# A change to a kernel

A Trainium2 kernel in raw Bass. Each change is traced through the code before it is run; then its result is given, and at the end why.

## The inputs

The reference program's inputs, by name, type and shape:

~~~text
r_bottom_output: float32 [2048, 128]
ids: int32 [2048, 26]
tbl_0: float32 [1250, 128]
tbl_1: float32 [12500, 128]
tbl_2: float32 [1250, 128]
tbl_3: float32 [12500, 128]
tbl_4: float32 [125000, 128]
tbl_5: float32 [1250, 128]
tbl_6: float32 [1000, 128]
tbl_7: float32 [1250, 128]
tbl_8: float32 [12500, 128]
tbl_9: float32 [1250, 128]
tbl_10: float32 [12500, 128]
tbl_11: float32 [12500, 128]
tbl_12: float32 [1250, 128]
tbl_13: float32 [12500, 128]
tbl_14: float32 [1000, 128]
tbl_15: float32 [12500, 128]
tbl_16: float32 [12500, 128]
tbl_17: float32 [1000, 128]
tbl_18: float32 [1250, 128]
tbl_19: float32 [1250, 128]
tbl_20: float32 [1000, 128]
tbl_21: float32 [1000, 128]
tbl_22: float32 [1250, 128]
tbl_23: float32 [1250, 128]
tbl_24: float32 [1250, 128]
tbl_25: float32 [1250, 128]
W_top1: float32 [479, 512]
b_top1: float32 [512]
W_top2: float32 [512, 256]
b_top2: float32 [256]
W_top3: float32 [256, 1]
~~~

## The kernel

This version passes the check below.

~~~python
import concourse.bass as bass
from concourse import mybir
from contextlib import ExitStack
P = 128
BATCH = 2048
TILES = BATCH // P
D = 128
TABLES = 26
SLOTS = TABLES + 1
PAD = 32
GRP = P // 4
NG = SLOTS - 1
N1, N2 = 512, 256
C1 = N1 // P
PAIRS = SLOTS * (SLOTS - 1) // 2
HALF = SLOTS // 2
CHUNKS = [min(P, PAIRS - P * c) for c in range(-(-PAIRS // P))]
ROUND = 4
GROUPS_PER_STEP = 8
GRAM_STEPS = GRP // GROUPS_PER_STEP
PAIR = 2 * P
PARTS = 3
def pair_row(f, g):
    return f * SLOTS - f * (f + 1) // 2 + g - f - 1
def w1_pieces():
    runs = [(SLOTS * max(0, f - HALF) + f, SLOTS, HALF - max(0, f - HALF), pair_row(f, HALF + 1 + max(0, f - HALF)))
            for f in range(SLOTS - 1)]
    runs += [(SLOTS * r + HALF + 1 + r, 1, HALF - r, pair_row(r, r + 1)) for r in range(HALF)]
    pieces = []
    for at, pitch, count, row in runs:
        for c in range(len(CHUNKS)):
            inside = [k for k in range(count) if P * c <= at + pitch * k < P * (c + 1)]
            if inside:
                pieces.append((c, at + pitch * inside[0] - P * c, pitch, len(inside), row + inside[0]))
    return pieces
def rounds_of(slots):
    runs = []
    for k in slots:
        if runs and runs[-1][-1] == k - 1 and len(runs[-1]) < ROUND:
            runs[-1].append(k)
        else:
            runs.append([k])
    rounds = []
    for run in runs:
        if rounds and sum(map(len, rounds[-1])) + len(run) <= ROUND:
            rounds[-1].append(run)
        else:
            rounds.append([run])
    return rounds
def build(nc, bottom, ids, tables, w1, b1, w2, b2, w3, out):
    fp32, bf16, fp16, i16 = mybir.dt.float32, mybir.dt.bfloat16, mybir.dt.float16, mybir.dt.int16
    ALU = mybir.AluOpType
    ACT = mybir.ActivationFunctionType
    hot_rows = min(tbl.shape[0] for tbl in tables)
    hot = [f for f in range(TABLES) if tables[f].shape[0] == hot_rows]
    HOT = len(hot)
    HC = -(-hot_rows // P)
    HP = hot_rows // HC
    assert HC * HP == hot_rows and hot_rows <= 2048
    hot_slots = rounds_of([1 + f for f in hot])
    rounds = rounds_of([k for k in range(SLOTS) if k - 1 not in hot])
    ROUNDS = len(rounds)
    COLUMNS = SLOTS - HOT
    per_bank = ((ROUNDS + 1) // 2, ROUNDS // 2)
    first_column = [sum(len(run) for rnd in rounds[:r] for run in rnd) for r in range(ROUNDS)]
    hot_buffer = [u % 2 if u < HOT - 1 or HOT % 2 == 0 else 2 for u in range(HOT)]
    bottom_v = bottom.rearrange("(p t) d -> p t d", t=TILES)
    ids_v = ids.rearrange("(p t) f -> p t f", t=TILES)
    with ExitStack() as ctx:
        def sb(name, shape, dt=fp32):
            return ctx.enter_context(nc.sbuf_tensor(name, shape, dt))
        def ps(name, shape, dt=fp32):
            return ctx.enter_context(nc.psum_tensor(name, shape, dt))
        def sem(name):
            return ctx.enter_context(nc.semaphore(name))
        ident = sb("ident", [P, P])
        ident_bf = sb("ident_bf", [P, P], bf16)
        ident_fp16 = sb("ident_fp16", [P, P], fp16)
        ids_all = sb("ids_all", [P, TILES, TABLES], mybir.dt.int32)
        ids_hot = sb("ids_hot", [P, HOT, TILES], fp16)
        ids_wide = sb("ids_wide", [P, HOT, BATCH], fp16)
        row_number = sb("row_number", [P, HC], fp16)
        row_wide = sb("row_wide", [P, HC, PAIR], fp16)
        tab = [sb(f"tab{k}", [HP, HC * D]) for k in range(2)]
        tab_parts = sb("tab_parts", [HP, HOT, PARTS, HC * D], bf16)
        onehot = [sb(f"onehot{k}", [HP, HC, PAIR], bf16) for k in range(max(hot_buffer) + 1)]
        hotT = sb("hotT", [P, HOT, BATCH])
        idx = [sb(f"idx{s}", [P, TABLES], mybir.dt.int32) for s in range(2)]
        X = [sb(f"X{s}", [P, COLUMNS, D]) for s in range(2)]
        XT = [sb(f"XT{s}", [P, P, PAD]) for s in range(2)]
        gram_sb = sb("gram_sb", [P, NG, GRP])
        Z = sb("Z", [P, NG, PAD])
        folded = sb("folded", [P, HALF, SLOTS])
        low_mask = sb("low_mask", [P, HALF, HALF])
        ZT = sb("ZT", [P, len(CHUNKS), P])
        bottomT = [sb(f"bottomT{s}", [P, P]) for s in range(2)]
        bottomT16 = [b[:].bitcast(i16).rearrange("d (p h) -> d h p", h=2) for b in bottomT]
        XT16 = [x[:].rearrange("d p f -> d (p f)").bitcast(i16).rearrange("d (p c) -> d p c", p=P) for x in XT]
        w1_sb = sb("w1_sb", [P, len(CHUNKS) + 1, N1])
        w2_sb = sb("w2_sb", [P, C1, N2])
        b1_sb = sb("b1_sb", [P, C1])
        b2_sb = sb("b2_sb", [P, N2])
        w3_sb = sb("w3_sb", [P, N2])
        h1 = sb("h1", [P, N1])
        h1T = sb("h1T", [P, C1, P])
        h2 = sb("h2", [P, N2])
        prod = sb("prod", [P, N2])
        ysum = sb("ysum", [P, 1])
        y = sb("y", [P, TILES])
        xt_ps = [ps(f"xt_ps{k}", [P, 2 * ROUND, P], bf16) for k in range(2)]
        gram_ps = ps("gram_ps", [P, 2, 512])
        hot_ps = ps("hot_ps", [P, PAIR])
        t_ps = ps("t_ps", [P, C1, P])
        h_ps = ps("h_ps", [P, N1])
        ids_in = [sem(f"ids_in{s}") for s in range(2)]
        bottom_in = [sem(f"bottom_in{s}") for s in range(2)]
        gathered = [[sem(f"gathered{s}_{r}") for r in range(ROUNDS)] for s in range(2)]
        mask_ones = sem("mask_ones")
        mask_ready = sem("mask_ready")
        folded_high = sem("folded_high")
        folded_all = sem("folded_all")
        bottomt_moved = sem("bottomt_moved")
        ident_zero = sem("ident_zero")
        ident_ready = sem("ident_ready")
        pads_zero = sem("pads_zero")
        w1_in = sem("w1_in")
        w2_in = sem("w2_in")
        vecs_in = sem("vecs_in")
        xt_full = [sem(f"xt_full{k}") for k in range(2)]
        xt_moved = [sem(f"xt_moved{k}") for k in range(2)]
        gram_full = sem("gram_full")
        gram_dve = sem("gram_dve")
        gram_act = sem("gram_act")
        z_ready = sem("z_ready")
        zt_full = sem("zt_full")
        zt_moved = sem("zt_moved")
        h1_full = sem("h1_full")
        h1_moved = sem("h1_moved")
        h1t_full = sem("h1t_full")
        h1t_moved = sem("h1t_moved")
        h2_full = sem("h2_full")
        h2_moved = sem("h2_moved")
        prod_done = sem("prod_done")
        y_ready = sem("y_ready")
        y_out = sem("y_out")
        all_ids_in = sem("all_ids_in")
        ids_hot_ready = sem("ids_hot_ready")
        idents_cast = sem("idents_cast")
        rows_counted = sem("rows_counted")
        rows_wide = sem("rows_wide")
        tab_in = [sem(f"tab_in{k}") for k in range(2)]
        tab_cast = sem("tab_cast")
        tab_rest = sem("tab_rest")
        wide_full = sem("wide_full")
        wide_moved = sem("wide_moved")
        onehot_ready = sem("onehot_ready")
        hot_full = sem("hot_full")
        hot_moved = sem("hot_moved")
        hot_steps = sem("hot_steps")
        hot_placed = sem("hot_placed")
        load_steps = sem("load_steps")
        gather_steps = sem("gather_steps")
        fold_steps = sem("fold_steps")
        block = ctx.enter_context(nc.Block())
        def slots_of(r):
            return [k for run in rounds[r] for k in run]
        def tables_of(r):
            return [k - 1 for k in slots_of(r) if k > 0]
        moves = [sum(len(rounds[r]) for r in range(k, ROUNDS, 2)) for k in range(2)]
        hot_moves, u0 = [], 0
        for rnd in hot_slots:
            for run in rnd:
                hot_moves.append((u0, run))
                u0 += len(run)
        def moves_before(r):
            return sum(len(rounds[q]) for q in range(r % 2, r, 2))
        def wait(eng, s, value):
            if not (isinstance(value, int) and value <= 0):
                eng.wait_ge(s, value)
        def pipeline(eng, step):
            last = TILES // 2 - 1
            step(0, 0, 0, False, True)
            step(1, 0, 1, True, True)
            with eng.Fori(1, last) as n:
                step(2 * n, n, 0, True, True)
                step(2 * n + 1, n, 1, True, True)
            step(2 * last, last, 0, True, False)
            step(2 * last + 1, last, 1, True, False)
        @block.sync
        def _(sp):
            def load_tile(t, s):
                wait(sp, xt_full[1], per_bank[1] * (t - 1))
                sp.sem_inc(load_steps, 1)
                sp.dma_start(idx[s][:], ids_v[:, t, :]).then_inc(ids_in[s], 16)
                sp.dma_start(X[s][:, 0, :], bottom_v[:, t, :]).then_inc(bottom_in[s], 16)
            load_tile(0, 0)
            sp.dma_start(ids_all[:], ids_v).then_inc(all_ids_in, 16)
            for u, f in enumerate(hot):
                wait(sp, tab_rest, 2 * (u - 1))
                sp.dma_start(tab[u % 2][:], tables[f].rearrange("(p c) d -> p (c d)", p=HP)
                             ).then_inc(tab_in[u % 2], 16)
            load_tile(1, 1)
            for c, row, pitch, count, w_row in w1_pieces():
                sp.dma_start(w1_sb[row:row + pitch * (count - 1) + 1:pitch, c, :],
                             w1[w_row:w_row + count, :]).then_inc(w1_in, 16)
            sp.dma_start(w1_sb[:, len(CHUNKS), :], w1[PAIRS:PAIRS + D, :]).then_inc(w1_in, 16)
            sp.dma_start(w2_sb[:], w2.rearrange("(p c) n -> p c n", c=C1)).then_inc(w2_in, 16)
            sp.dma_start(b1_sb[:], b1.rearrange("(p c) -> p c", c=C1)).then_inc(vecs_in, 16)
            sp.dma_start(b2_sb[:], b2.rearrange("(o n) -> o n", o=1).to_broadcast([P, N2])).then_inc(vecs_in, 16)
            sp.dma_start(w3_sb[:], w3.rearrange("n o -> o n").to_broadcast([P, N2])).then_inc(vecs_in, 16)
            with sp.Fori(1, TILES // 2) as n:
                load_tile(2 * n, 0)
                load_tile(2 * n + 1, 1)
            sp.wait_ge(y_ready, TILES)
            sp.dma_start(out.rearrange("(p t) o -> p (t o)", t=TILES), y[:]).then_inc(y_out, 16)
            sp.wait_ge(y_out, 16)
        w1_loads = 1 + len(w1_pieces())
        @block.gpsimd
        def _(pool):
            def gather(t, n, s):
                pool.wait_ge(ids_in[s], 16 * (n + 1))
                wait(pool, xt_full[1], per_bank[1] * (t - 1))
                pool.sem_inc(gather_steps, 1)
                for r in range(ROUNDS):
                    for f in tables_of(r):
                        column = first_column[r] + slots_of(r).index(1 + f)
                        pool.indirect_dma_start(X[s][:, column, :], None, tables[f],
                                                bass.IndirectOffsetOnAxis(idx[s][:, f:f + 1], 0)
                                                ).then_inc(gathered[s][r], 16)
            pool.memset(ident[:], 0.0).then_inc(ident_zero, 1)
            pool.wait_ge(ident_zero, 1)
            pool.affine_select(out=ident[:], in_=ident[:], compare_op=ALU.not_equal, fill=1.0, base=0,
                               pattern=[[-1, P]], channel_multiplier=1).then_inc(ident_ready, 1)
            pool.memset(low_mask[:], 1.0).then_inc(mask_ones, 1)
            pool.wait_ge(mask_ones, 1)
            pool.affine_select(out=low_mask[:], in_=low_mask[:], compare_op=ALU.is_ge, fill=0.0, base=0,
                               pattern=[[-1, HALF], [1, HALF]], channel_multiplier=0).then_inc(mask_ready, 1)
            pool.iota(row_number[:], pattern=[[1, HC]], base=0, channel_multiplier=HC,
                      allow_small_or_imprecise_dtypes=True).then_inc(rows_counted, 1)
            gather(0, 0, 0)
            gather(1, 0, 1)
            with pool.Fori(1, TILES // 2) as n:
                gather(2 * n, n, 0)
                gather(2 * n + 1, n, 1)
        @block.tensor
        def _(pe):
            def spread_ids():
                banks = [gram_ps[:, 0, :], gram_ps[:, 1, :], t_ps[:].rearrange("p c n -> p (c n)"), h_ps[:]]
                pe.wait_ge(idents_cast, 2)
                pe.wait_ge(ids_hot_ready, HOT)
                pe.wait_ge(pads_zero, 3)
                for k in range(HOT * TILES // 4):
                    u, four = k % HOT, k // HOT
                    wait(pe, wide_moved, k - 3)
                    for j in range(4):
                        t = 4 * four + j
                        mm = pe.matmul(banks[k % 4][:, P * j:P * (j + 1)],
                                       ids_hot[:, u, t:t + 1].to_broadcast([P, P]), ident_fp16[:],
                                       start=True, stop=True)
                    mm.then_inc(wide_full, 1)
            def lookup(m, u, part_from, part_to):
                if part_from == 0:
                    pe.wait_ge(onehot_ready, HOT * m + u + 1)
                    wait(pe, hot_moved, HOT * m + u)
                for k in range(part_from, part_to):
                    part, c = k // HC, k % HC
                    mm = pe.matmul(hot_ps[:], tab_parts[:, u, part, D * c:D * (c + 1)],
                                   onehot[hot_buffer[u]][:, c, :], start=(k == 0), stop=(k == PARTS * HC - 1))
                if part_to == PARTS * HC:
                    mm.then_inc(hot_full, 1)
            def lookup_segment(m, j):
                half = PARTS * HC // 2
                lookup(m, j // 2, half * (j % 2), half * (j % 2 + 1))
            def transposes(t, n, s, r):
                k = r % 2
                if r == 0:
                    pe.wait_ge(bottom_in[s], 16 * (n + 1))
                pe.wait_ge(gathered[s][r], 16 * len(tables_of(r)) * (n + 1))
                wait(pe, xt_moved[k], moves[k] * t + moves_before(r))
                for j in range(len(slots_of(r))):
                    halves = X[s][:, first_column[r] + j, :].bitcast(bf16).rearrange("p (d h) -> p h d", h=2)
                    for h in range(2):
                        mm = pe.transpose(xt_ps[k][:, 2 * j + h, :], halves[:, h, :], ident_bf[:])
                mm.then_inc(xt_full[k], 1)
            def gram(t, s, r):
                if r == 0:
                    pe.wait_ge(xt_moved[0], moves[0] * (t + 1))
                    pe.wait_ge(xt_moved[1], moves[1] * (t + 1))
                    pe.wait_ge(hot_placed, len(hot_moves) * (t + 1))
                wait(pe, gram_dve, GRAM_STEPS * t + r)
                wait(pe, gram_act, GRAM_STEPS * t + r)
                for k in range(GROUPS_PER_STEP):
                    grp = GROUPS_PER_STEP * r + k
                    four = XT[s][:, 4 * grp:4 * (grp + 1), :]
                    mm = pe.matmul(gram_ps[:, k // 4, (k % 4) * 4 * NG:(k % 4 + 1) * 4 * NG],
                                   four.rearrange("d q f -> d (q f)"), four[:, :, 1:SLOTS], start=True, stop=True)
                mm.then_inc(gram_full, 1)
            def z_transposes(t):
                pe.wait_ge(folded_all, t + 1)
                pairs = folded[:].rearrange("p r c -> p (r c)")
                for c, k in enumerate(CHUNKS):
                    mm = pe.transpose(t_ps[0:k, c, :], pairs[:, P * c:P * c + k], ident[:])
                mm.then_inc(zt_full, 1)
            def layer1(t, s):
                pe.wait_ge(w1_in, 16 * w1_loads)
                pe.wait_ge(bottomt_moved, t + 1)
                pe.wait_ge(zt_moved, t + 1)
                wait(pe, h2_moved, t)
                for c, k in enumerate(CHUNKS):
                    pe.matmul(h_ps[:], ZT[0:k, c, :], w1_sb[0:k, c, :], start=(c == 0), stop=False)
                pe.matmul(h_ps[:], bottomT[s][:], w1_sb[:, len(CHUNKS), :], start=False,
                          stop=True).then_inc(h1_full, 1)
            def h1_transposes(t):
                pe.wait_ge(h1_moved, t + 1)
                chunks = h1[:].rearrange("b (p c) -> b c p", c=C1)
                for c in range(C1):
                    mm = pe.transpose(t_ps[:, c, :], chunks[:, c, :], ident[:])
                mm.then_inc(h1t_full, 1)
            def layer2(t):
                pe.wait_ge(w2_in, 16)
                pe.wait_ge(h1t_moved, C1 * (t + 1))
                for c in range(C1):
                    mm = pe.matmul(h_ps[:, 0:N2], h1T[:, c, :], w2_sb[:, c, :], start=(c == 0), stop=(c == C1 - 1))
                mm.then_inc(h2_full, 1)
            def step(t, n, s, mlp, lookups):
                segments = iter(range(HOT * s, HOT * (s + 1)))
                def segment():
                    if lookups:
                        lookup_segment(n + 1, next(segments))
                transposes(t, n, s, 0)
                transposes(t, n, s, 1)
                segment()
                transposes(t, n, s, 2)
                transposes(t, n, s, 3)
                if mlp:
                    z_transposes(t - 1)
                transposes(t, n, s, 4)
                transposes(t, n, s, 5)
                if mlp:
                    layer1(t - 1, 1 - s)
                segment()
                if mlp:
                    h1_transposes(t - 1)
                gram(t, s, 0)
                if mlp:
                    layer2(t - 1)
                gram(t, s, 1)
                segment()
                gram(t, s, 2)
                segment()
                gram(t, s, 3)
                segment()
            assert ROUNDS == 6 and GRAM_STEPS == 4 and HOT == 5
            spread_ids()
            for u in range(HOT):
                pe.wait_ge(tab_rest, 2 * (u + 1))
                lookup(0, u, 0, PARTS * HC)
            pe.wait_ge(ident_ready, 1)
            pe.wait_ge(wide_moved, HOT * TILES // 4)
            pipeline(pe, step)
            z_transposes(TILES - 1)
            layer1(TILES - 1, 1)
            h1_transposes(TILES - 1)
            layer2(TILES - 1)
        def move_xt(eng, copy, t, n, s, r):
            k = r % 2
            eng.wait_ge(xt_full[k], per_bank[k] * t + r // 2 + 1)
            wait(eng, gram_full, GRAM_STEPS * (t - 1))
            j = 0
            for run in rounds[r]:
                m = len(run)
                dst = XT16[s][:, :, 2 * run[0]:2 * (run[0] + m)].rearrange("d (grp q) c -> d c q grp", q=4)
                src = xt_ps[k][:, 2 * j:2 * (j + m), :].bitcast(i16).rearrange("d c (q grp) -> d c q grp", q=4)
                copy(dst, src).then_inc(xt_moved[k], 1)
                j += m
        def move_gram(eng, copy, t, r, quadrants, done):
            eng.wait_ge(gram_full, GRAM_STEPS * t + r + 1)
            wait(eng, z_ready, t)
            for q in quadrants:
                rows = slice(PAD * q, PAD * (q + 1))
                src = gram_ps[rows, :, 0:16 * NG].rearrange("p b (m n) -> p b m n", n=4 * NG)
                dst = gram_sb[rows, :, GROUPS_PER_STEP * r:GROUPS_PER_STEP * (r + 1)]
                last = copy(dst.rearrange("p g (b m) -> p b m g", b=2), src[:, :, :, NG * q:NG * (q + 1)])
            last.then_inc(done, 1)
        @block.vector
        def _(dve):
            copy = nc.vector.tensor_copy
            def z_blocks(t):
                dve.wait_ge(gram_dve, GRAM_STEPS * (t + 1))
                dve.wait_ge(gram_act, GRAM_STEPS * (t + 1))
                wait(dve, folded_all, t)
                dve.transpose(Z[:].rearrange("p g f -> p (g f)"),
                              gram_sb[:].rearrange("p g r -> p (g r)")).then_inc(z_ready, 1)
                dve.wait_ge(z_ready, t + 1)
                wait(dve, zt_full, t)
                dve.tensor_copy(folded[:], Z[:, HALF:NG, 0:SLOTS]).then_inc(folded_high, 1)
                dve.wait_ge(folded_high, t + 1)
                dve.sem_inc(fold_steps, 1)
                dve.copy_predicated(folded[:, :, HALF + 1:SLOTS], low_mask[:].bitcast(mybir.dt.int32),
                                    Z[:, 0:HALF, 0:HALF].rearrange("p g f -> p f g")).then_inc(folded_all, 1)
            def one_hot(m, u):
                wait(dve, wide_moved, u + 1 if isinstance(m, int) and m == 0 else HOT * TILES // 4)
                before = [v for v in range(u) if hot_buffer[v] == hot_buffer[u]]
                if before:
                    dve.wait_ge(hot_full, HOT * m + before[-1] + 1)
                else:
                    last = max(v for v in range(HOT) if hot_buffer[v] == hot_buffer[u])
                    wait(dve, hot_full, HOT * (m - 1) + last + 1)
                ids_of = ids_wide[0:HP, u:u + 1, bass.ds(PAIR * m, PAIR)]
                dve.tensor_tensor(onehot[hot_buffer[u]][:], ids_of.to_broadcast([HP, HC, PAIR]),
                                  row_wide[0:HP], ALU.is_equal).then_inc(onehot_ready, 1)
            def move_bottom(t, s):
                dve.wait_ge(xt_full[0], per_bank[0] * t + 1)
                wait(dve, h1_full, t - 1)
                dve.tensor_copy(bottomT16[s], xt_ps[0][:, 0:2, :].bitcast(i16)).then_inc(bottomt_moved, 1)
            def move_zt(t):
                dve.wait_ge(zt_full, t + 1)
                wait(dve, h1_full, t)
                dve.tensor_copy(ZT[:], t_ps[:, 0:len(CHUNKS), :]).then_inc(zt_moved, 1)
            def layer3(t):
                dve.wait_ge(h2_full, t + 1)
                wait(dve, prod_done, t)
                dve.tensor_tensor(h2[:], h_ps[:, 0:N2], b2_sb[:], ALU.add).then_inc(h2_moved, 1)
                dve.wait_ge(h2_moved, t + 1)
                wait(dve, y_ready, t)
                dve.scalar_tensor_tensor(prod[:], h2[:], 0.0, w3_sb[:], ALU.max, ALU.mult,
                                         accum_out=ysum[:]).then_inc(prod_done, 1)
                dve.wait_ge(prod_done, t + 1)
                dve.tensor_copy(y[:, bass.ds(t, 1)], ysum[:]).then_inc(y_ready, 1)
            def step(t, n, s, mlp, lookups):
                move_bottom(t, s)
                move_xt(dve, copy, t, n, s, 0)
                if lookups and s == 0:
                    one_hot(n + 1, 0)
                move_xt(dve, copy, t, n, s, 2)
                if mlp:
                    move_zt(t - 1)
                move_xt(dve, copy, t, n, s, 4)
                if lookups:
                    one_hot(n + 1, (1, 3)[s])
                move_gram(dve, copy, t, 0, (0, 1), gram_dve)
                if mlp:
                    layer3(t - 1)
                move_gram(dve, copy, t, 1, (0, 1), gram_dve)
                if lookups:
                    one_hot(n + 1, (2, 4)[s])
                move_gram(dve, copy, t, 2, (0, 1), gram_dve)
                move_gram(dve, copy, t, 3, (0, 1), gram_dve)
                z_blocks(t)
            for s in range(2):
                dve.memset(XT[s][:, :, SLOTS:PAD], 0.0).then_inc(pads_zero, 1)
            dve.memset(t_ps[:], 0.0).then_inc(pads_zero, 1)
            dve.wait_ge(ident_ready, 1)
            dve.tensor_copy(ident_fp16[:], ident[:]).then_inc(idents_cast, 1)
            dve.tensor_copy(ident_bf[:], ident[:]).then_inc(idents_cast, 1)
            dve.wait_ge(all_ids_in, 16)
            for u, f in enumerate(hot):
                dve.tensor_copy(ids_hot[:, u, :], ids_all[:, :, f]).then_inc(ids_hot_ready, 1)
            dve.wait_ge(rows_counted, 1)
            dve.tensor_copy(row_wide[:], row_number[:].rearrange("p (c o) -> p c o", o=1
                                                                 ).to_broadcast([P, HC, PAIR])).then_inc(rows_wide, 1)
            dve.wait_ge(rows_wide, 1)
            for u in range(HOT):
                dve.wait_ge(tab_cast, 2 * u + 1)
                dve.tensor_tensor(tab[u % 2][:], tab[u % 2][:], tab_parts[:, u, 0, :], ALU.subtract).then_inc(tab_rest, 1)
                if u >= 1:
                    one_hot(0, u - 1)
                dve.wait_ge(tab_cast, 2 * u + 2)
                dve.tensor_tensor(tab_parts[:, u, 2, :], tab[u % 2][:], tab_parts[:, u, 1, :],
                                  ALU.subtract).then_inc(tab_rest, 1)
            one_hot(0, HOT - 1)
            dve.wait_ge(mask_ready, 1)
            dve.wait_ge(vecs_in, 48)
            pipeline(dve, step)
            move_zt(TILES - 1)
            layer3(TILES - 1)
        @block.scalar
        def _(act):
            copy = nc.scalar.copy
            def move_h1(t):
                act.wait_ge(h1_full, t + 1)
                wait(act, h1t_full, t)
                act.copy(h1[:], h_ps[:]).then_inc(h1_moved, 1)
            def relu_h1(t):
                act.wait_ge(h1t_full, t + 1)
                wait(act, h2_full, t)
                for c in range(C1):
                    act.activation(h1T[:, c, :], t_ps[:, c, :], ACT.Relu,
                                   bias=b1_sb[:, c:c + 1]).then_inc(h1t_moved, 1)
            def keep_hot(m, u):
                act.wait_ge(hot_full, HOT * m + u + 1)
                act.sem_inc(hot_steps, 1)
                act.copy(hotT[:, u, bass.ds(PAIR * m, PAIR)], hot_ps[:]).then_inc(hot_moved, 1)
            def place_hot(t, n, s):
                act.wait_ge(hot_moved, HOT * (n + 1))
                wait(act, gram_full, GRAM_STEPS * (t - 1))
                act.sem_inc(hot_steps, 1)
                for u0, run in hot_moves:
                    dst = XT[s][:, :, run[0]:run[0] + len(run)].rearrange("d (grp q) c -> d c q grp", q=4)
                    src = hotT[:, u0:u0 + len(run), bass.ds(P * t, P)].rearrange("d c (q grp) -> d c q grp", q=4)
                    act.copy(dst, src).then_inc(hot_placed, 1)
            def step(t, n, s, mlp, lookups):
                place_hot(t, n, s)
                move_xt(act, copy, t, n, s, 1)
                if lookups and s == 1:
                    keep_hot(n + 1, 2)
                move_xt(act, copy, t, n, s, 3)
                move_xt(act, copy, t, n, s, 5)
                if mlp:
                    move_h1(t - 1)
                if lookups and s == 0:
                    keep_hot(n + 1, 0)
                if mlp:
                    relu_h1(t - 1)
                move_gram(act, copy, t, 0, (2, 3), gram_act)
                move_gram(act, copy, t, 1, (2, 3), gram_act)
                if lookups and s == 1:
                    keep_hot(n + 1, 3)
                move_gram(act, copy, t, 2, (2, 3), gram_act)
                if lookups and s == 0:
                    keep_hot(n + 1, 1)
                move_gram(act, copy, t, 3, (2, 3), gram_act)
                if lookups and s == 1:
                    keep_hot(n + 1, 4)
            for u in range(HOT):
                act.wait_ge(tab_in[u % 2], 16 * (u // 2 + 1))
                act.copy(tab_parts[:, u, 0, :], tab[u % 2][:]).then_inc(tab_cast, 1)
                for k in range(4 * u, 4 * (u + 1)):
                    act.wait_ge(wide_full, k + 1)
                    bank = [gram_ps[:, 0, :], gram_ps[:, 1, :], t_ps[:].rearrange("p c n -> p (c n)"), h_ps[:]][k % 4]
                    v, four = k % HOT, k // HOT
                    act.copy(ids_wide[:, v, 4 * P * four:4 * P * (four + 1)], bank).then_inc(wide_moved, 1)
                act.wait_ge(tab_rest, 2 * u + 1)
                act.copy(tab_parts[:, u, 1, :], tab[u % 2][:]).then_inc(tab_cast, 1)
            for u in range(HOT):
                keep_hot(0, u)
            act.wait_ge(vecs_in, 48)
            pipeline(act, step)
            move_h1(TILES - 1)
            relu_h1(TILES - 1)
_INS = (["r_bottom_output", "ids"] + [f"tbl_{f}" for f in range(TABLES)]
        + ["W_top1", "b_top1", "W_top2", "b_top2", "W_top3"])
def kernel(**inputs):
    import numpy as _np
    import concourse.bacc as _bacc
    from concourse import mybir as _mybir
    from concourse.bass_utils import run_bass_kernel_spmd as _run
    nc = _bacc.Bacc("TRN2", target_bir_lowering=False, num_devices=1)
    arrays, dram = {}, {}
    for name in _INS:
        a = _np.ascontiguousarray(inputs[name])
        arrays[f"in_{name}_dram"] = a
        dram[name] = nc.dram_tensor(f"in_{name}_dram", a.shape, _mybir.dt.from_np(a.dtype),
                                    kind="ExternalInput").ap()
    out = nc.dram_tensor("out_0_dram", (BATCH, 1), _mybir.dt.float32, kind="ExternalOutput").ap()
    build(nc, dram["r_bottom_output"], dram["ids"], [dram[f"tbl_{f}"] for f in range(TABLES)],
          dram["W_top1"], dram["b_top1"], dram["W_top2"], dram["b_top2"], dram["W_top3"], out)
    r = _run(nc, [arrays], core_ids=[0])
    return r.results[0]["out_0_dram"]
~~~

## The check

Each version is built for the chip and then run in the instruction-level simulator with its race detector on. The run must end, and the outputs must be finite and agree with the reference within bounds. A version can fail by a data race, a semaphore race, a deadlock, NaN or inf, wrong values, a read of memory that it has not written, or a refusal by the build. The simulator fills memory that was never written with NaN and refuses most reads of bytes that still belong to an earlier tile.

## Change 1, to the kernel above

~~~diff
--- before.py
+++ after.py
@@ -23,15 +23,14 @@
 def pair_row(f, g):
     return f * SLOTS - f * (f + 1) // 2 + g - f - 1
 def w1_pieces():
-    runs = [(SLOTS * max(0, f - HALF) + f, SLOTS, HALF - max(0, f - HALF), pair_row(f, HALF + 1 + max(0, f - HALF)))
-            for f in range(SLOTS - 1)]
-    runs += [(SLOTS * r + HALF + 1 + r, 1, HALF - r, pair_row(r, r + 1)) for r in range(HALF)]
+    runs = [(NG * r, NG - r, pair_row(r, NG), -1) for r in range(HALF + 1)]
+    runs += [(NG * r + NG - r, r, pair_row(NG - r, NG - r + 1), 1) for r in range(1, HALF)]
     pieces = []
-    for at, pitch, count, row in runs:
-        for c in range(len(CHUNKS)):
-            inside = [k for k in range(count) if P * c <= at + pitch * k < P * (c + 1)]
-            if inside:
-                pieces.append((c, at + pitch * inside[0] - P * c, pitch, len(inside), row + inside[0]))
+    for at, count, row, step in runs:
+        while count:
+            inside = min(count, P - at % P)
+            pieces.append((at // P, at % P, inside, row, step))
+            at, count, row = at + inside, count - inside, row + step * inside
     return pieces
 def rounds_of(slots):
     runs = []
@@ -81,17 +80,17 @@
         ids_wide = sb("ids_wide", [P, HOT, BATCH], fp16)
         row_number = sb("row_number", [P, HC], fp16)
         row_wide = sb("row_wide", [P, HC, PAIR], fp16)
-        tab = [sb(f"tab{k}", [HP, HC * D]) for k in range(2)]
         tab_parts = sb("tab_parts", [HP, HOT, PARTS, HC * D], bf16)
         onehot = [sb(f"onehot{k}", [HP, HC, PAIR], bf16) for k in range(max(hot_buffer) + 1)]
         hotT = sb("hotT", [P, HOT, BATCH])
+        tab = [hotT[0:HP, u, BATCH - HC * D:BATCH] for u in range(HOT)]
         idx = [sb(f"idx{s}", [P, TABLES], mybir.dt.int32) for s in range(2)]
         X = [sb(f"X{s}", [P, COLUMNS, D]) for s in range(2)]
         XT = [sb(f"XT{s}", [P, P, PAD]) for s in range(2)]
         gram_sb = sb("gram_sb", [P, NG, GRP])
         Z = sb("Z", [P, NG, PAD])
-        folded = sb("folded", [P, HALF, SLOTS])
-        low_mask = sb("low_mask", [P, HALF, HALF])
+        folded = sb("folded", [P, HALF + 1, NG])
+        fill_mask = sb("fill_mask", [P, HALF - 1, HALF - 1])
         ZT = sb("ZT", [P, len(CHUNKS), P])
         bottomT = [sb(f"bottomT{s}", [P, P]) for s in range(2)]
         bottomT16 = [b[:].bitcast(i16).rearrange("d (p h) -> d h p", h=2) for b in bottomT]
@@ -148,7 +147,7 @@
         idents_cast = sem("idents_cast")
         rows_counted = sem("rows_counted")
         rows_wide = sem("rows_wide")
-        tab_in = [sem(f"tab_in{k}") for k in range(2)]
+        tab_in = [sem(f"tab_in{u}") for u in range(HOT)]
         tab_cast = sem("tab_cast")
         tab_rest = sem("tab_rest")
         wide_full = sem("wide_full")
@@ -196,13 +195,12 @@
             load_tile(0, 0)
             sp.dma_start(ids_all[:], ids_v).then_inc(all_ids_in, 16)
             for u, f in enumerate(hot):
-                wait(sp, tab_rest, 2 * (u - 1))
-                sp.dma_start(tab[u % 2][:], tables[f].rearrange("(p c) d -> p (c d)", p=HP)
-                             ).then_inc(tab_in[u % 2], 16)
+                sp.dma_start(tab[u], tables[f].rearrange("(p c) d -> p (c d)", p=HP)).then_inc(tab_in[u], 16)
             load_tile(1, 1)
-            for c, row, pitch, count, w_row in w1_pieces():
-                sp.dma_start(w1_sb[row:row + pitch * (count - 1) + 1:pitch, c, :],
-                             w1[w_row:w_row + count, :]).then_inc(w1_in, 16)
+            for c, row, count, w_row, step in w1_pieces():
+                end = w_row + step * count
+                sp.dma_start(w1_sb[row:row + count, c, :],
+                             w1[w_row:None if end < 0 else end:step, :]).then_inc(w1_in, 16)
             sp.dma_start(w1_sb[:, len(CHUNKS), :], w1[PAIRS:PAIRS + D, :]).then_inc(w1_in, 16)
             sp.dma_start(w2_sb[:], w2.rearrange("(p c) n -> p c n", c=C1)).then_inc(w2_in, 16)
             sp.dma_start(b1_sb[:], b1.rearrange("(p c) -> p c", c=C1)).then_inc(vecs_in, 16)
@@ -231,10 +229,10 @@
             pool.wait_ge(ident_zero, 1)
             pool.affine_select(out=ident[:], in_=ident[:], compare_op=ALU.not_equal, fill=1.0, base=0,
                                pattern=[[-1, P]], channel_multiplier=1).then_inc(ident_ready, 1)
-            pool.memset(low_mask[:], 1.0).then_inc(mask_ones, 1)
+            pool.memset(fill_mask[:], 1.0).then_inc(mask_ones, 1)
             pool.wait_ge(mask_ones, 1)
-            pool.affine_select(out=low_mask[:], in_=low_mask[:], compare_op=ALU.is_ge, fill=0.0, base=0,
-                               pattern=[[-1, HALF], [1, HALF]], channel_multiplier=0).then_inc(mask_ready, 1)
+            pool.affine_select(out=fill_mask[:], in_=fill_mask[:], compare_op=ALU.is_ge, fill=0.0,
+                               base=2 - HALF, pattern=[[1, HALF - 1], [1, HALF - 1]], channel_multiplier=0).then_inc(mask_ready, 1)
             pool.iota(row_number[:], pattern=[[1, HC]], base=0, channel_multiplier=HC,
                       allow_small_or_imprecise_dtypes=True).then_inc(rows_counted, 1)
             gather(0, 0, 0)
@@ -393,11 +391,12 @@
                               gram_sb[:].rearrange("p g r -> p (g r)")).then_inc(z_ready, 1)
                 dve.wait_ge(z_ready, t + 1)
                 wait(dve, zt_full, t)
-                dve.tensor_copy(folded[:], Z[:, HALF:NG, 0:SLOTS]).then_inc(folded_high, 1)
+                dve.tensor_copy(folded[:], Z[:, ::-1, 0:HALF + 1].rearrange("p g f -> p f g")).then_inc(folded_high, 1)
                 dve.wait_ge(folded_high, t + 1)
                 dve.sem_inc(fold_steps, 1)
-                dve.copy_predicated(folded[:, :, HALF + 1:SLOTS], low_mask[:].bitcast(mybir.dt.int32),
-                                    Z[:, 0:HALF, 0:HALF].rearrange("p g f -> p f g")).then_inc(folded_all, 1)
+                dve.copy_predicated(folded[:, 1:HALF, HALF + 1:NG], fill_mask[:].bitcast(mybir.dt.int32),
+                                    Z[:, HALF + 1:NG, NG - 1:HALF:-1].rearrange("p g f -> p f g")
+                                    ).then_inc(folded_all, 1)
             def one_hot(m, u):
                 wait(dve, wide_moved, u + 1 if isinstance(m, int) and m == 0 else HOT * TILES // 4)
                 before = [v for v in range(u) if hot_buffer[v] == hot_buffer[u]]
@@ -462,11 +461,11 @@
             dve.wait_ge(rows_wide, 1)
             for u in range(HOT):
                 dve.wait_ge(tab_cast, 2 * u + 1)
-                dve.tensor_tensor(tab[u % 2][:], tab[u % 2][:], tab_parts[:, u, 0, :], ALU.subtract).then_inc(tab_rest, 1)
+                dve.tensor_tensor(tab[u], tab[u], tab_parts[:, u, 0, :], ALU.subtract).then_inc(tab_rest, 1)
                 if u >= 1:
                     one_hot(0, u - 1)
                 dve.wait_ge(tab_cast, 2 * u + 2)
-                dve.tensor_tensor(tab_parts[:, u, 2, :], tab[u % 2][:], tab_parts[:, u, 1, :],
+                dve.tensor_tensor(tab_parts[:, u, 2, :], tab[u], tab_parts[:, u, 1, :],
                                   ALU.subtract).then_inc(tab_rest, 1)
             one_hot(0, HOT - 1)
             dve.wait_ge(mask_ready, 1)
@@ -523,15 +522,15 @@
                 if lookups and s == 1:
                     keep_hot(n + 1, 4)
             for u in range(HOT):
-                act.wait_ge(tab_in[u % 2], 16 * (u // 2 + 1))
-                act.copy(tab_parts[:, u, 0, :], tab[u % 2][:]).then_inc(tab_cast, 1)
+                act.wait_ge(tab_in[u], 16)
+                act.copy(tab_parts[:, u, 0, :], tab[u]).then_inc(tab_cast, 1)
                 for k in range(4 * u, 4 * (u + 1)):
                     act.wait_ge(wide_full, k + 1)
                     bank = [gram_ps[:, 0, :], gram_ps[:, 1, :], t_ps[:].rearrange("p c n -> p (c n)"), h_ps[:]][k % 4]
                     v, four = k % HOT, k // HOT
                     act.copy(ids_wide[:, v, 4 * P * four:4 * P * (four + 1)], bank).then_inc(wide_moved, 1)
                 act.wait_ge(tab_rest, 2 * u + 1)
-                act.copy(tab_parts[:, u, 1, :], tab[u % 2][:]).then_inc(tab_cast, 1)
+                act.copy(tab_parts[:, u, 1, :], tab[u]).then_inc(tab_cast, 1)
             for u in range(HOT):
                 keep_hot(0, u)
             act.wait_ge(vecs_in, 48)
~~~

### Trace

1. The hunks, in order.
 - `w1_pieces`: new runs `(at, count, row, step)`, and pieces cut at chunk edges.
 - `tab`: two SBUF buffers go; `tab[u]` becomes a view of `hotT`, columns `BATCH - HC*D` to `BATCH` of slot u.
 - `folded` becomes [P,14,26]; `low_mask` [P,13,13] becomes `fill_mask` [P,12,12].
 - `tab_in`: five semaphores in place of two.
 - sync: the wait on `tab_rest` before the table loads goes; the W1 loads use a step of 1 or -1 in DRAM.
 - gpsimd: new mask pattern, `base=2 - HALF`.
 - vector: the first fold copy reads `Z[:, ::-1, 0:14]`; `copy_predicated` has new ranges; the subtractions use `tab[u]`.
 - scalar: `tab_in[u]` is waited on at 16; the copies use `tab[u]`.

2. Meaning of Z. The gram's moving operand is `four[:, :, 1:SLOTS]`, so Z[g, f] is the pair (slot f, slot g+1), with g 0..25 and f 0..31. The first copy gives folded[r, c] = Z[25-c, r], the pair (r, 26-c). It is a wanted pair when 26-c > r, so c < 26-r. For r=0, c=0..25 is the pairs (0,26) down to (0,1); for r=7, c=0..18 is (7,26) down to (7,8); for r=13, c=0..12 is (13,26) down to (13,14).

3. Do the shapes agree? folded is 14 by 26, and `Z[:, ::-1, 0:14]` permuted to p f g is 14 by 26. The fill writes `folded[:, 1:13, 14:26]`, 12 by 12. Its data `Z[:, 14:26, 25:13:-1]`, permuted, is f=25..14 by g=14..25, 12 by 12. The mask is 12 by 12. They agree.

4. Does the fill write the right pair? Element [i, j] has r=i+1, c=14+j and reads Z[14+j, 25-i], the pair (26-r, c+1). The mask keeps 1.0 where -11+i+j >= 0. The required place is c >= 26-r, that is 14+j >= 25-i, that is i+j >= 11: the same. Trips: r=1 fills only c=25 with (25,26); r=7 (i=6) fills j=5..11, c=19..25, with (19,20) to (19,26); r=12 fills c=14..25 with (14,15) to (14,26). No wanted entry of step 2 is overwritten.

5. Do W1's rows follow that order? First runs: at=26r, count 26-r, starting row `pair_row(r, 26)`, step -1. r=0: row 25 down to 0, end = -1, turned into None, so Python's negative index is avoided. r=1: 27-1+26-1-1=50, down to 26, end=25. Second runs: at=26r+26-r, count r, row `pair_row(26-r, 27-r)`, step 1, matching (26-r, c+1). Sums: 273 + 78 = 351 = `PAIRS`. The last run, r=13, covers 338..350, so it ends at 351; the transposes read `pairs[:, 256:351]` at most. The unused tail 351..363 of folded is never read.

6. Chunk edges. r=4 second run: at=126, count 4: two rows at 126 of chunk 0, then two at 0 of chunk 1, row advanced by 2. r=9 second run: at=251, count 9: five in chunk 1, four in chunk 2. That makes 26 runs and 28 pieces; `w1_loads` is 29, and PE waits for 464 = 16*29, counted by the same function. Every partition that layer1 reads (128, 128, 95) is loaded.

7. Reverse steps: legal operands? The VectorE pages list unit step ±1 as a mode condition, and all dims besides dim 0 are plain element steps. The copy uses steps 1 and -32, the predicated data -1 and 32; addresses stay in Z (832 elements). The W1 source steps -512 elements between rows with a contiguous inner run of 512; the reversed dim is in DRAM, while the SBUF side keeps forward partitions. The Trainium skill does not say that a negative DRAM step is refused. No printed line refuses either use.

8. Do the fold's orderings hold? `z_ready` at t+1 precedes the copy; `zt_full` at t protects folded from overwrite before PE's transposes of t-1; `folded_high` separates the copy from the fill; `folded_all` gates PE and the next transpose into Z. All remain. `mask_ready` is awaited before `pipeline`, and the mask's memset and select are separated by `mask_ones`. Values in the masked-out places of Z are gram or pad zeros, hence finite.

9. Does `hotT` get overwritten while it is still a table? `keep_hot(0, u)` writes columns 0..255 of slot u; the view starts at 2048-128*HC, and reaches 0 only with HC=16, the assert's limit, so the slice is always in bounds. Final readers of `tab[u]`: ACT's second copy, and VectorE's second subtraction, which incs `tab_rest` to 2u+2. PE does `pe.wait_ge(tab_rest, 2 * (u + 1))` before `lookup(0, u, ...)`, whose `hot_full` ACT awaits in `keep_hot(0, u)`. VectorE itself waited for `tab_cast` 2u+2, so ACT's read is in the chain. Later `keep_hot(m, u)` come after that on ACT, so the larger m, whose columns surely overlap, are ordered as well.

10. Table loads. Each `tab[u]` is a separate slot, loaded once, before which nothing touches that slot; so removal of the sync wait opens no reuse. ACT waits for 16 on its own semaphore, a full DMA count with one increment source. VectorE's first subtraction waits for `tab_cast` 2u+1, which follows that wait. The in-place result is read by ACT after `tab_rest` 2u+1, directly, and by VectorE's second subtraction after `tab_cast` 2u+2, which is transitive. The removed wait also throttled `load_tile(1, 1)`, whose buffers are fresh, and the W1 loads, also fresh. Deadlock becomes less possible, as SP no longer waits there.

11. Is hotT read by `place_hot` before the real values? It waits for `hot_moved` at 5*(n+1), and columns 128t..128t+127 lie in the 256 columns of m=n. Partitions above HP are also written by the [128, 256] copy. Closed.

12. Operands: the subtraction mixes fp32 and bf16 with both inputs starting at partition 0; `tab[u]` is already an access pattern of [HP, HC*D], matching the DMA's source. Space falls by the two tab buffers against 52 bytes more in folded per partition.

13. Weighing. The riskiest new access is ACT's write of `hotT` over the table views; `pe.wait_ge(tab_rest, 2 * (u + 1))` followed by `hot_full` closes it. The index algebra agrees for all three trips. What remains is the acceptance of reversed slices, against which nothing printed speaks. The forecast is a pass.

Verdict before the run: it passes the check (chance of passing: 85 in 100).

### Result

The version was refused by the build.

~~~text
ValueError: I-64: neuron-cc cannot compile the DMA traced at kernel.py:202. Its source access pattern on in_W_top1_dram is [[-512, 26], [1, 512]] ([step, count] in elements, after Bass reshaped it to match the other side), starting at element 12800. Dim 0 has a step of -512, and only a later dim may step backwards through DRAM. Issue one DMA for each step of dim 0, or copy in forward order and reorder afterwards (a matmul with a flipped identity reverses the partitions of finite values).
  line 557, in kernel: r = _run(nc, [arrays], core_ids=[0])
~~~

## Trying a fix

The refused DMA reads `in_W_top1_dram` with [[-512, 26], [1, 512]] from element 12800. The first run of `w1_pieces`, r=0, has at=0, count 26, row `pair_row(0, 26)` = 25 and step -1. It fits in chunk 0, so it stays one piece; with rows of 512 elements, 25 * 512 = 12800, and the added slice `w1[w_row:None if end < 0 else end:step, :]` puts -512 on dim 0. All 14 runs with step -1 share the fault, except in pieces of one row. Each reversed row needs a DMA of its own, with a forward slice. Cutting these runs in `w1_pieces` serves both the loads and the count in `w1_loads`, and keeps the new fold and its contiguous partitions. The step 1 runs can stay whole.

~~~diff
--- before.py
+++ after.py
@@ -29,6 +29,6 @@
     for at, count, row, step in runs:
         while count:
-            inside = min(count, P - at % P)
-            pieces.append((at // P, at % P, inside, row, step))
+            inside = min(count, P - at % P) if step > 0 else 1
+            pieces.append((at // P, at % P, inside, row))
             at, count, row = at + inside, count - inside, row + step * inside
     return pieces
@@ -198,8 +198,7 @@
                 sp.dma_start(tab[u], tables[f].rearrange("(p c) d -> p (c d)", p=HP)).then_inc(tab_in[u], 16)
             load_tile(1, 1)
-            for c, row, count, w_row, step in w1_pieces():
-                end = w_row + step * count
+            for c, row, count, w_row in w1_pieces():
                 sp.dma_start(w1_sb[row:row + count, c, :],
-                             w1[w_row:None if end < 0 else end:step, :]).then_inc(w1_in, 16)
+                             w1[w_row:w_row + count, :]).then_inc(w1_in, 16)
             sp.dma_start(w1_sb[:, len(CHUNKS), :], w1[PAIRS:PAIRS + D, :]).then_inc(w1_in, 16)
             sp.dma_start(w2_sb[:], w2.rearrange("(p c) n -> p c n", c=C1)).then_inc(w2_in, 16)
~~~

The reversed runs become 273 DMAs of one row and the forward runs stay 14 pieces, so every DRAM step is positive. With the last block of `W_top1` that makes 288 loads; PE's wait follows to 16 * 288 = 4608. New risks are that larger count and the many small DMAs. The first refusal may also have hidden one on VectorE, whose fold copy and fill use reversed SBUF slices. The row mapping is unchanged, so a pass is likelier. Chance of passing: 81 in 100.

The patched version passed the check.

The run confirms that forward DRAM slices end the refusal and that the reversed VectorE slices are accepted; the patched version was not run on a chip. The patch cures the fault for the check and keeps the new fold. It gives up the 14 multi-row reversed loads for 273 one-row DMAs. "Each reversed row needs a DMA of its own" is too strong: the message also allows a forward copy reordered afterwards. No other DMA slices backwards.

## Why change 1 failed

The rule that decides the case comes from the message: dim 0 of a DMA may not step backwards through DRAM, and only a later dim may. The kernel before the change read `w1[w_row:w_row + count, :]` forwards and put its stride on the SBUF side, so its DRAM side never stepped backwards.

On a chip. The build refuses this version, so no program exists and nothing reaches a chip.

The trace in hindsight. Step 7 reached the right operand and closed it wrongly, with "No printed line refuses either use." It noted that "the reversed dim is in DRAM, while the SBUF side keeps forward partitions" and took the absence of an objection for permission. It did not mark that this dim is dim 0 of the DMA's pattern, unlike the VectorE reversals, which sit in later dims.

Step 5 had already worked out rows 25 down to 0 for r=0, which gives a negative leading step. The kernel before the change had no backward DRAM slice, so nothing that had passed the check vouched for one.

Step 13 named reversed slices as what remained, but repeated the error with "against which nothing printed speaks" and ranked ACT's write of `hotT` over the table views as the riskiest access. The patched version keeps that alias, the fold and the mask unchanged, and passes. The 28 pieces and the wait for 464 in step 6 were right for the failing version; the patched version has 287 pieces and waits for 4608.

To carry over. When a layout change reverses the order in which a DMA reads DRAM rows, write out its [step, count] list and see whether dim 0 has a negative step; this build refuses that, while a reversed later dim of a VectorE operand was accepted here.
